# A change to a kernel

A Trainium2 kernel in Tile. Each change is traced through the code before it is run; then its result is given, and at the end why.

## The inputs

From the reference program:

~~~python
kernel_name = 'mk_adj_resnorm_d4_adj_256_9939f9'
~~~

The reference program's inputs, by name, type and shape:

~~~text
x: float32 [3327, 256]
adj: int32 [3327, 3327]
L0_gnn_Wq: float32 [128, 256]
L0_gnn_Wk: float32 [128, 256]
L1_gnn_W: float32 [256, 256]
L1_gnn_a: float32 [512, 1]
L2_gnn_Wq: float32 [256, 256]
L2_gnn_bq: float32 [256]
L2_gnn_Wk: float32 [256, 256]
L2_gnn_bk: float32 [256]
L2_gnn_Wv: float32 [256, 256]
L2_gnn_bv: float32 [256]
L3_gnn_W0: float32 [256, 256]
L3_gnn_W1: float32 [256, 256]
L3_gnn_a1: float32 [512, 1]
L3_gnn_W2: float32 [256, 256]
L3_gnn_a2: float32 [512, 1]
L3_gnn_W3: float32 [256, 256]
L3_gnn_a3: float32 [512, 1]
~~~

## The kernel

This version passes the check below.

~~~python
from collections import deque
from contextlib import ExitStack
import concourse.bass as bass
import concourse.tile as tile
from concourse import bass_isa, mybir
from concourse._compat import with_exitstack
F32 = mybir.dt.float32
I32 = mybir.dt.int32
U8 = mybir.dt.uint8
U16 = mybir.dt.uint16
AF = mybir.ActivationFunctionType
ALU = mybir.AluOpType
AX = mybir.AxisListType
PSUM = bass.MemoryType.PSUM
DRAM = bass.MemoryType.DRAM
P = 128
D = 256
H = 128
LA = 2
CH = 512
ALPHA = 0.01
BETA = 1.0 - ALPHA
LN_EPS = 1e-5
COS_EPS = 1e-4
TINY = 1e-37
MAGIC = 1597463007.0
@with_exitstack
def gnn_stack(ctx: ExitStack, tc: tile.TileContext, a: dict, N: int, out: bass.AP):
    nc = tc.nc
    NT = (N + P - 1) // P
    NP = NT * P
    NB = (NP + CH - 1) // CH
    LASTP = N - (NT - 1) * P
    assert LASTP == P - 1
    def bw(b):
        return min(CH, NP - b * CH)
    def tiles_of(b):
        return range(4 * b, min(4 * b + 4, NT))
    const = ctx.enter_context(tc.tile_pool(name="const", bufs=1))
    big = ctx.enter_context(tc.tile_pool(name="big", bufs=1))
    wts = ctx.enter_context(tc.tile_pool(name="wts", bufs=1))
    cols = ctx.enter_context(tc.tile_pool(name="cols", bufs=2))
    mpool = ctx.enter_context(tc.tile_pool(name="mpool", bufs=2))
    work = ctx.enter_context(tc.tile_pool(name="work", bufs=2))
    dram = ctx.enter_context(tc.tile_pool(name="dram", bufs=1, space=DRAM))
    ps_o = ctx.enter_context(tc.tile_pool(name="ps_o", bufs=5, space=PSUM))
    ps_b = ctx.enter_context(tc.tile_pool(name="ps_b", bufs=3, space=PSUM))
    def bank(name):
        return ps_b.tile([P, CH], F32, tag="pb", name=name)
    engines = mybir.EngineType
    start = tc.manual_schedule(
        engines={engines.PE, engines.Activation, engines.DVE, engines.Pool}
    )
    start.__enter__()
    ones = const.tile([P, P], F32, name="ones")
    nc.vector.memset(ones, 1.0)
    turned = bank("turned")
    for _ in range(8):
        nc.tensor.matmul(turned[:, :P], ones, ones, start=True, stop=True)
    count = const.tile([P, P], F32, name="count")
    nc.vector.memset(count[:, 0:1], 1.0)
    n = 1
    while n < P:
        nc.vector.tensor_scalar(
            count[:, n : 2 * n], count[:, :n], float(n), None, ALU.add
        )
        n *= 2
    part = const.tile([P, P], F32, name="part")
    nc.vector.memset(part, 1.0 / (4 * P))
    for k in range(4):
        nc.tensor.matmul(turned[:, :P], count, part, start=(k == 0), stop=(k == 3))
    ident = const.tile([P, P], F32, name="ident")
    nc.vector.tensor_tensor(ident, turned[:, :P], count, ALU.is_equal)
    ispad = ident[:, P - 1 : P]
    notpad = const.tile([P, 1], F32, name="notpad")
    nc.vector.tensor_scalar(notpad, ispad, -1.0, 1.0, ALU.mult, ALU.add)
    V = [
        [big.tile([P, D + 1], F32, name=f"v{i}_{t}") for t in range(NT)]
        for i in range(2)
    ]
    FT = [big.tile([P, 2, CH], F32, name=f"ft{g}") for g in range(NB)]
    mask_d = [dram.tile([P, NT * bw(b)], U8, name=f"mask_d{b}") for b in range(NB)]
    s_d = [dram.tile([1, bw(b)], F32, name=f"s_d{b}") for b in range(NB)]
    a_d = {k: dram.tile([1, 4 * P], F32, name=f"a_d{k}") for k in ("1", "3a", "3b", "3c")}
    x_d = {
        k: [dram.tile([P, D], F32, name=f"x{k}_d{t}") for t in range(NT)]
        for k in ("2", "3c")
    }
    def load(name, shape, src, pool=wts, tag=None):
        t = pool.tile(shape, F32, tag=tag or name, name=name)
        nc.sync.dma_start(t, src)
        return t
    def load_w(name, pool=wts, tag=None):
        src = a[name].rearrange("(h p) n -> p h n", p=P)
        return load("w_" + name, [P, 2, a[name].shape[1]], src, pool, tag)
    w = {}
    def rsqrt(dst, v, n):
        g = cols.tile([P, n], I32, tag="rs_g", name="rs_g")
        nc.vector.tensor_scalar(g, v.bitcast(I32), -0.5, MAGIC, ALU.mult, ALU.add)
        y = g.bitcast(F32)
        vh = cols.tile([P, n], F32, tag="rs_v", name="rs_v")
        nc.vector.tensor_scalar(vh, v, -0.5, None, ALU.mult)
        for k in range(3):
            q = cols.tile([P, n], F32, tag="rs_q", name="rs_q")
            nc.vector.tensor_tensor(q, y, y, ALU.mult)
            nc.vector.tensor_tensor(q, q, vh, ALU.mult)
            z = dst if k == 2 else cols.tile([P, n], F32, tag="rs_y", name="rs_y")
            nc.vector.scalar_tensor_tensor(z, q, 1.5, y, ALU.add, ALU.mult)
            y = z
    def times(wt, v):
        pr = bank("pr")
        for f in range(2):
            for h in range(2):
                nc.tensor.matmul(
                    pr[:, 2 * f : 2 * f + 2],
                    wt[:, h, f * P : (f + 1) * P],
                    v[:, 2 * h : 2 * h + 2],
                    start=(h == 0),
                    stop=(h == 1),
                )
        return pr[:, :4]
    def gat_rows(key, wt, v):
        c = wts.tile([P, 4], F32, tag="wa", name="wa")
        nc.scalar.copy(
            c.rearrange("p (i f) -> p f i", i=2),
            times(wt, v).rearrange("p (f i) -> p f i", i=2),
        )
        yield
        pr = bank("prt")
        nc.tensor.transpose(pr[:4, :P], c, ident)
        rt = wts.tile([4, P], F32, tag="rt", name="rt")
        nc.scalar.copy(rt, pr[:4, :P])
        nc.sync.dma_start(a_d[key].rearrange("o (c n) -> (o c) n", n=P), rt)
        r = wts.tile([P, 2, D], F32, tag="row_" + key, name="row_" + key)
        nc.sync.dma_start(
            r.rearrange("p i n -> p (i n)"),
            a_d[key].rearrange("o n -> (o n)").partition_broadcast(P),
        )
        w["row_" + key] = r
    def load_a(key):
        return load("a_" + key, [P, 4], a["a_" + key])
    def setup1():
        w["1"] = load_w("l1_w")
        wt = load_w("l1_wt", wts, "scratch0")
        v = load_a("1")
        yield
        yield from gat_rows("1", wt, v)
    def setup2():
        wq = load_w("l2_wq", wts, "scratch1")
        wk = load_w("l2_wk", wts, "scratch2")
        bq = load("bq", [P, 2], a["l2_bq"])
        w["v"] = load_w("l2_wvt")
        bv = wts.tile([P, D], F32, tag="bv", name="bv")
        nc.sync.dma_start(bv, a["l2_bv"].partition_broadcast(P))
        w["bv"] = bv
        yield
        pg = bank("pg")
        for f in range(2):
            for h in range(2):
                nc.tensor.matmul(
                    pg[:, f * D : (f + 1) * D],
                    wq[:, h, f * P : (f + 1) * P],
                    wk[:, h, :],
                    start=(h == 0),
                    stop=(h == 1),
                )
        G = wts.tile([P, 2, D], F32, tag="G", name="G")
        nc.scalar.copy(G.rearrange("p s d -> p (s d)"), pg)
        yield
        pu = bank("pu")
        for f in range(2):
            for h in range(2):
                nc.tensor.matmul(
                    pu[:, f : f + 1],
                    wk[:, h, f * P : (f + 1) * P],
                    bq[:, h : h + 1],
                    start=(h == 0),
                    stop=(h == 1),
                )
        u = wts.tile([P, 2], F32, tag="u", name="u")
        nc.scalar.copy(u, pu[:, :2])
        w["G"], w["u"] = G, u
    def setup3a():
        w0t = load_w("l3_w0t", wts, "scratch1")
        w1 = load_w("l3_w1", wts, "scratch2")
        w1t = load_w("l3_w1t", wts, "scratch0")
        v = load_a("3a")
        yield
        pw = bank("pw")
        for f in range(2):
            for h in range(2):
                nc.tensor.matmul(
                    pw[:, f * D : (f + 1) * D],
                    w0t[:, h, f * P : (f + 1) * P],
                    w1[:, h, :],
                    start=(h == 0),
                    stop=(h == 1),
                )
        w01 = wts.tile([P, 2, D], F32, tag="w01", name="w01")
        nc.scalar.copy(w01.rearrange("p s d -> p (s d)"), pw)
        w["3a"] = w01
        yield
        c = wts.tile([P, 4], F32, tag="w1a", name="w1a")
        nc.scalar.copy(c, times(w1t, v))
        yield
        yield from gat_rows("3a", w0t, c)
    def setup3(key, n):
        w[key] = load_w(f"l3_w{n}")
        wt = load_w(f"l3_w{n}t", wts, "scratch1")
        v = load_a(key)
        yield
        yield from gat_rows(key, wt, v)
    def setups():
        for g in (setup1(), setup2(), setup3a(), setup3("3b", 2), setup3("3c", 3)):
            yield from g
            yield
    xTs = {}
    def load_xT(g):
        wd = bw(g)
        xT = work.tile([P, 2, CH], F32, tag="x4k", name="xT", bufs=2)
        src = a["xT"].rearrange("(h p) n -> p h n", p=P)
        if g == 0:
            for q, c in ((nc.scalar, 0), (nc.sync, D)):
                q.dma_start(xT[:, :, c : c + D], src[:, :, c : c + D])
        else:
            nc.sync.dma_start(xT[:, :, :wd], src[:, :, g * CH : g * CH + wd])
        xTs[g] = xT
    def load_x(g):
        for t in tiles_of(g):
            nc.sync.dma_start(V[0][t][:, :D], a["x"][t * P : (t + 1) * P, :])
    def prep0(g):
        wd = bw(g)
        xT = xTs[g]
        ts_ = tiles_of(g)
        ss = cols.tile([P, 2, 4], F32, tag="ss", name="ss")
        if len(ts_) < 4:
            nc.vector.memset(ss, 1.0)
        qks = []
        def squares(k):
            for i in range(2):
                s = qks[k][:, i * H : (i + 1) * H]
                c = ss[:, i, k : k + 1]
                jk = work.tile([P, H], F32, tag=f"sq{i}", name=f"sq{i}", bufs=1)
                if g < 2 and i == 1:
                    nc.vector.tensor_tensor_reduce(
                        jk, s, s, 1.0, 0.0, ALU.mult, ALU.add, c
                    )
                else:
                    nc.scalar.activation(jk, s, AF.Square, accum_out=c)
        for k, t in enumerate(ts_):
            pm = bank("pqk")
            for h in range(2):
                nc.tensor.matmul(
                    pm[:, : 2 * H],
                    xT[:, h, k * P : (k + 1) * P],
                    w["qk"][:, h, :],
                    start=(h == 0),
                    stop=(h == 1),
                )
            tag, bufs = ("y", 6) if g % 2 else ("qk", 4)
            qk = work.tile([P, 2 * H], F32, tag=tag, name="qk", bufs=bufs)
            if g in (1, 2):
                nc.scalar.copy(qk, pm[:, : 2 * H])
            else:
                nc.vector.tensor_copy(qk, pm[:, : 2 * H])
            qks.append(qk)
            if g == 0:
                squares(k)
        yield
        if g > 0:
            for k in range(len(ts_)):
                squares(k)
            yield
        sf = ss.rearrange("p i k -> p (i k)")
        nc.vector.tensor_scalar(sf, sf, COS_EPS * COS_EPS, None, ALU.max)
        rn = cols.tile([P, 8], F32, tag="rn", name="rn")
        rsqrt(rn, sf, 8)
        if g == 1:
            yield
        for k in range(len(ts_)):
            for i in (1, 0):
                s = qks[k][:, i * H : (i + 1) * H]
                c = rn[:, 4 * i + k : 4 * i + k + 1]
                if i == 0:
                    nc.scalar.mul(s, s, c)
                else:
                    nc.vector.tensor_scalar(s, s, c, None, ALU.mult)
        yield
        for i in (1, 0):
            pt = bank("pqkT")
            for k, t in enumerate(ts_):
                s = qks[k][:, i * H : (i + 1) * H]
                nc.tensor.transpose(pt[:, k * P : (k + 1) * P], s, ident)
            if i == 1 and g == 0:
                nc.vector.tensor_copy(FT[g][:, i, :wd], pt[:, :wd])
            else:
                nc.scalar.copy(FT[g][:, i, :wd], pt[:, :wd])
    masks = {}
    def new_mask(b):
        return mpool.tile([P, NT * CH], U8, tag="mask", name="mask")
    def mask(b, j, n=1):
        wd = bw(b)
        return masks[b][:, j * wd : (j + n) * wd]
    def fetch_mask(b):
        m = new_mask(b)
        nc.sync.dma_start(m[:, : NT * bw(b)], mask_d[b])
        return m
    adj_sum = {}
    stages = {}
    adj_order = deque((b, j) for b in range(NB) for j in range(0, NT, 2))
    def load_adj():
        if not adj_order:
            return
        b, j = adj_order.popleft()
        wd = bw(b)
        st = work.tile([P, 2 * CH], I32, tag="stage", name="stage", bufs=3)
        src = a["adj_a"][b] if wd == CH else a["adj_z"]
        nc.sync.dma_start(st[:, : 2 * wd], src[:, j * wd : (j + 2) * wd])
        stages[b, j] = st
    def take_adj(b, j):
        wd = bw(b)
        st = stages.pop((b, j))[:, : 2 * wd]
        nc.vector.tensor_scalar(mask(b, j, 2), st, 0, None, ALU.is_gt)
        if j == 0:
            adj_sum[b] = st
        elif j == 2:
            acc = work.tile([P, 2 * CH], I32, tag="acc", name="acc", bufs=1)
            acc = acc[:, : 2 * wd]
            nc.vector.tensor_tensor(acc, adj_sum[b], st, ALU.add)
            adj_sum[b] = acc
        else:
            acc = adj_sum[b]
            nc.vector.tensor_tensor(acc, acc, st, ALU.add)
    anyadj = {}
    def sum_adj(b):
        wd = bw(b)
        acc = adj_sum.pop(b)
        af = work.tile([P, CH], F32, tag="e", name="af", bufs=5)
        nc.vector.tensor_tensor(
            af[:, :wd], acc[:, :wd], acc[:, wd : 2 * wd], ALU.add
        )
        n = len(tiles_of(b))
        pa = bank("pasum")
        for k in range(n):
            nc.tensor.transpose(
                pa[:, k * P : (k + 1) * P], af[:, k * P : (k + 1) * P], ident
            )
        am = cols.tile([P, 4], F32, tag="am0", name="am0")
        nc.vector.tensor_reduce(
            am[:, :n], pa[:, :wd].rearrange("p (k q) -> p k q", q=P), AX.X, ALU.add
        )
        nc.vector.tensor_scalar(am[:, :n], am[:, :n], 0.0, 0.5, ALU.is_gt, ALU.mult)
        anyadj[b] = am
    def masked(b, j, t_):
        wd = bw(b)
        e = work.tile([P, CH], F32, tag="e", name="e", bufs=5)
        nc.vector.scalar_tensor_tensor(
            e[:, :wd], t_[:, :wd], 0.0, mask(b, j), ALU.add, ALU.mult
        )
        return e
    def weights0(b, j):
        wd = bw(b)
        if j % 2 == 0:
            take_adj(b, j)
            load_adj()
        ps = bank("ps")
        nc.tensor.matmul(
            ps[:, :wd],
            FT[j // 4][:, 0, (j % 4) * P : (j % 4 + 1) * P],
            FT[b][:, 1, :wd],
            start=True,
            stop=True,
        )
        t_ = work.tile([P, CH], F32, tag="a", name="ex", bufs=3)
        nc.scalar.activation(t_[:, :wd], ps[:, :wd], AF.Exp)
        return masked(b, j, t_)
    gq = {}
    def block2(b):
        wd = bw(b)
        g = work.tile([P, 2, CH], F32, tag="x4k", name="gT", bufs=2)
        for o in range(2):
            pm = bank("pgq")
            for h in range(2):
                nc.tensor.matmul(
                    pm[:, :wd],
                    w["G"][:, h, o * P : (o + 1) * P],
                    FT[b][:, h, :wd],
                    start=(h == 0),
                    stop=(h == 1),
                )
            nc.scalar.activation(
                g[:, o, :wd], pm[:, :wd], AF.Identity, bias=w["u"][:, o : o + 1]
            )
            yield
        gm = cols.tile([P, 2], F32, tag="gm", name="gm")
        nc.vector.tensor_reduce(
            gm, g[:, :, :wd], AX.X, ALU.max, apply_absolute_value=True
        )
        nc.vector.tensor_tensor(gm, gm, gm, ALU.mult)
        g1 = cols.tile([P, 1], F32, tag="g1", name="g1")
        nc.vector.tensor_tensor(g1, gm[:, 0:1], gm[:, 1:2], ALU.add)
        yield
        pn = bank("pn")
        nc.tensor.matmul(pn[:, :1], ones, g1, start=True, stop=True)
        yield
        n2 = cols.tile([P, 1], F32, tag="n2", name="n2")
        nc.vector.tensor_scalar(n2, pn[:, :1], TINY, None, ALU.max)
        off = cols.tile([P, 1], F32, tag="off", name="off")
        rsqrt(off, n2, 1)
        nc.vector.tensor_tensor(off, off, n2, ALU.mult)
        nc.vector.tensor_scalar(off, off, -1.0, 80.0, ALU.mult, ALU.add)
        nc.vector.tensor_scalar(off, off, 0.0, None, ALU.min)
        gq[b] = g, off
    def weights2(b, j):
        wd = bw(b)
        g, off = gq[b]
        ps = bank("ps")
        for h in range(2):
            nc.tensor.matmul(
                ps[:, :wd],
                FT[j // 4][:, h, (j % 4) * P : (j % 4 + 1) * P],
                g[:, h, :wd],
                start=(h == 0),
                stop=(h == 1),
            )
        t_ = work.tile([P, CH], F32, tag="a", name="ex", bufs=3)
        nc.scalar.activation(
            t_[:, :wd], ps[:, :wd], AF.Exp, bias=off, scale=1.0 / D**0.5
        )
        return masked(b, j, t_)
    class Gat:
        def __init__(self, key):
            self.row = w["row_" + key]
            self.sd = cols.tile([P, 2, NT], F32, tag="sd", name="sd")
            self.th = cols.tile([P, NT], F32, tag="th", name="th")
            self.rh = cols.tile([P, NT], F32, tag="rh", name="rh")
            self.nrh = cols.tile([P, NT], F32, tag="nrh", name="nrh")
            self.u = {}
        def scores(self, t, x):
            for i in range(2):
                jk = work.tile([P, D], F32, tag="ejunk", name="ejunk", bufs=2)
                nc.vector.tensor_tensor_reduce(
                    jk,
                    x,
                    self.row[:, i, :],
                    1.0,
                    0.0,
                    ALU.mult,
                    ALU.add,
                    self.sd[:, i, t : t + 1],
                )
        def shift(self, n):
            mx = cols.tile([P, 2], F32, tag="mx", name="mx")
            nc.vector.tensor_reduce(mx, self.sd[:, :, :n], AX.X, ALU.max)
            am = cols.tile([P, 2], F32, tag="am", name="am")
            nc.gpsimd.partition_all_reduce(am, mx, P, bass_isa.ReduceOp.max)
            self.nd = cols.tile([P, 1], F32, tag="nd", name="nd")
            self.nc = cols.tile([P, 1], F32, tag="ncs", name="ncs")
            self.ub = cols.tile([P, 1], F32, tag="ub", name="ub")
            nc.vector.tensor_scalar(self.nd, am[:, 1:2], -BETA, None, ALU.mult)
            nc.vector.tensor_tensor(self.nc, am[:, 0:1], am[:, 1:2], ALU.add)
            nc.vector.tensor_scalar(
                self.nc, self.nc, -BETA, 60.0, ALU.mult, ALU.add
            )
            nc.vector.tensor_scalar(self.nc, self.nc, 0.0, None, ALU.min)
            nc.vector.tensor_tensor(self.ub, self.nc, self.nd, ALU.subtract)
        def keys(self, lo, hi):
            d = self.sd[:, 1, lo:hi]
            nc.scalar.activation(self.th[:, lo:hi], d, AF.Exp, bias=self.nd)
            nc.scalar.activation(
                self.rh[:, lo:hi], d, AF.Exp, bias=self.nc, scale=ALPHA
            )
            nc.vector.tensor_scalar(
                self.nrh[:, lo:hi], self.rh[:, lo:hi], -1.0, None, ALU.mult
            )
        def rows(self, b):
            n = len(tiles_of(b))
            pr = bank("psr")
            nc.tensor.transpose(pr[:n, :P], self.sd[:, 0, 4 * b : 4 * b + n], ident)
            r = cols.tile([4, P], F32, tag="srow", name="srow")
            nc.scalar.copy(r[:n], pr[:n, :P])
            nc.sync.dma_start(s_d[b].rearrange("o (k p) -> (o k) p", p=P), r[:n])
        def block(self, b):
            wd = bw(b)
            u = work.tile([P, CH], F32, tag="u", name="u", bufs=2)
            nc.sync.dma_start(
                u[:, :wd], s_d[b].rearrange("o n -> (o n)").partition_broadcast(P)
            )
            for _ in range(6):
                yield
            nc.scalar.activation(
                u[:, :wd], u[:, :wd], AF.Exp, bias=self.ub, scale=BETA
            )
            self.u[b] = u
        def weights(self, b, j):
            wd = bw(b)
            t_ = work.tile([P, CH], F32, tag="a", name="re", bufs=3)
            nc.scalar.activation(
                t_[:, :wd],
                self.u[b][:, :wd],
                AF.Relu,
                bias=self.nrh[:, j : j + 1],
                scale=self.th[:, j : j + 1],
            )
            e = work.tile([P, CH], F32, tag="e", name="e", bufs=5)
            nc.vector.scalar_tensor_tensor(
                e[:, :wd],
                t_[:, :wd],
                self.rh[:, j : j + 1],
                mask(b, j),
                ALU.add,
                ALU.mult,
            )
            return e
    def turn(x4, n, out):
        half = "p k (n t) -> p t k n"
        pl = work.tile([P, 4, 2, D], U16, tag="x4k", name="planes", bufs=2)
        for t in range(2):
            nc.scalar.copy(pl[:, :n, t, :], x4[:, :n, :].bitcast(U16).rearrange(half, t=2)[:, t])
        yield
        tr = work.tile([P, 16, P], U16, tag="stage", name="turned", bufs=3)
        nc.sync.dma_start_transpose(
            out=tr[:, : 4 * n, :], in_=pl[:, :n].rearrange("p k t n -> p (k t n)")
        )
        for _ in range(3):
            yield
        trv = tr[:, : 4 * n, :].rearrange("p (k t h) i -> p t k h i", t=2, h=2)
        for t in range(2):
            nc.vector.tensor_copy(out(t), trv[:, t])
        yield
    class Sum:
        def __init__(self):
            self.acc = cols.tile([P, D], F32, tag="xsum", name="xsum")
            nc.gpsimd.memset(self.acc, 0.0)
        def add(self, t, x):
            r = LASTP if t == NT - 1 else P
            nc.vector.tensor_tensor(self.acc[:r], self.acc[:r], x[:r], ALU.add)
        def close(self, v):
            pm = bank("pmean")
            nc.tensor.matmul(pm[:, :D], ones, self.acc, start=True, stop=True)
            row = work.tile([P, D], F32, tag="mrow", name="mrow", bufs=1)
            nc.scalar.mul(row, pm[:, :D], 1.0 / N)
            nc.sync.dma_start(v[P - 1 : P, :D], row[P - 1 : P, :])
    def finish(L, b, pos):
        cur, nxt = V[L.i % 2], V[(L.i + 1) % 2]
        ts_ = list(tiles_of(b))
        n = len(ts_)
        wd = bw(b)
        st = cols.tile([P, 4, 2], F32, tag="st", name="st")
        ys = []
        def stats(k):
            bn = cols.tile([P, nc.vector.BN_STATS_DIM], F32, tag="bn", name="bn")
            nc.vector.bn_stats(bn, ys[k])
            nc.vector.bn_aggr(st[:, k, :], bn)
        def follow(ks, vals):
            for k in ks:
                L.sum.add(ts_[k], vals[k])
                if L.gat_next is not None:
                    L.gat_next.scores(ts_[k], vals[k])
        if L.key == "0":
            am = anyadj.pop(b)[:, :n]
            z_ = cols.tile([P, 4], F32, tag="zc", name="zc")
            for k in range(n):
                nc.vector.tensor_scalar(
                    z_[:, k : k + 1], pos[k][:, D : D + 1], TINY, None, ALU.max
                )
            c1 = cols.tile([P, 4], F32, tag="c1", name="c1")
            nc.vector.reciprocal(c1[:, :n], z_[:, :n])
            nc.vector.tensor_tensor(c1[:, :n], c1[:, :n], am, ALU.mult)
            for k in range(n):
                y = work.tile([P, D], F32, tag="y", name="y", bufs=6)
                nc.scalar.mul(y, pos[k][:, :D], c1[:, k : k + 1])
                ys.append(y)
            yield
            z0 = cols.tile([P, 4], F32, tag="z0", name="z0")
            nc.vector.tensor_scalar(z0[:, :n], z_[:, :n], 0.1, None, ALU.is_lt)
            if b == NB - 1:
                nc.vector.tensor_tensor(
                    z0[:, n - 1 : n], z0[:, n - 1 : n], notpad, ALU.mult
                )
            c2 = cols.tile([P, 4], F32, tag="c2", name="c2")
            nc.vector.tensor_scalar(c2[:, :n], am, -1.0, 2.0, ALU.mult, ALU.add)
            for k, t in enumerate(ts_):
                nc.vector.scalar_tensor_tensor(
                    ys[k], cur[t][:, :D], c2[:, k : k + 1], ys[k], ALU.mult, ALU.add
                )
                if k % 2:
                    yield
            pl = bank("plone")
            nc.tensor.transpose(pl[:n, :P], z0[:, :n], ident)
            lone = cols.tile([4, P], U8, tag="lone", name="lone")
            nc.scalar.copy(lone[:n], pl[:n, :P])
            nc.sync.dma_start(mask_d[b], masks[b][:, : NT * wd])
            nc.sync.dma_start(
                mask_d[b][P - 1 : P, (NT - 1) * wd :].rearrange(
                    "o (k p) -> (o k) p", p=P
                ),
                lone[:n],
            )
            for k in range(n):
                stats(k)
                if k % 2:
                    yield
        else:
            p4 = work.tile([P, 4, D], F32, tag="stage", name="p4", bufs=3)
            for k, t in enumerate(ts_):
                ri = cols.tile([P, 1], F32, tag="ri", name="ri", bufs=4)
                nc.vector.tensor_scalar(
                    ri, pos[k][:, D : D + 1], TINY, None, ALU.max
                )
                nc.vector.reciprocal(ri, ri)
                nc.scalar.mul(p4[:, k, :], pos[k][:, :D], ri)
            if L.key in x_d:
                x4 = work.tile([P, 4, D], F32, tag="stage", name="x4", bufs=3)
                xr = [x4[:, k, :] for k in range(4)]
                for k, t in enumerate(ts_):
                    nc.sync.dma_start(xr[k], x_d[L.key][t])
            else:
                xr = [cur[t][:, :D] for t in ts_]
            yield
            es, pTs = {}, {}
            final = L.key == "3c" and b == NB - 1
            if L.key != "2" and not final:
                pT4 = work.tile([P, 4, 2, P], F32, tag="x4k", name="pT4", bufs=2)
                yield from turn(
                    p4,
                    n,
                    lambda t: pT4[:, :n].bitcast(U16).rearrange(
                        "p k h (i t) -> p t k h i", t=2
                    )[:, t],
                )
                pTs = {k: pT4[:, k] for k in range(n)}
            def turned(k):
                pt = bank("ppT")
                for h in range(2):
                    nc.tensor.transpose(
                        pt[:, h * P : (h + 1) * P], p4[:, k, h * P : (h + 1) * P], ident
                    )
                pT = work.tile([P, 2, P], F32, tag="y", name="pT", bufs=6)
                nc.vector.tensor_copy(pT.rearrange("p h n -> p (h n)"), pt[:, :D])
                pTs[k] = pT
            def projected(k):
                if L.key == "2":
                    src = p4[:, k, :]
                else:
                    pm = bank("pproj")
                    pT = pTs.pop(k)
                    for h in range(2):
                        nc.tensor.matmul(
                            pm[:, :D],
                            pT[:, h, :],
                            w[L.w][:, h, :],
                            start=(h == 0),
                            stop=(h == 1),
                        )
                    src = pm[:, :D]
                e = work.tile([P, D], F32, tag="elu_e", name="elu_e", bufs=2)
                nc.vector.tensor_scalar(e, src, 0.0, None, ALU.min)
                nc.scalar.activation(e, e, AF.Exp)
                if L.hidden:
                    y = work.tile([P, D], F32, tag="y", name="z", bufs=6)
                    nc.vector.tensor_scalar(y, src, 0.0, None, ALU.max)
                else:
                    y = work.tile([P, D], F32, tag="y", name="y", bufs=6)
                    nc.vector.scalar_tensor_tensor(
                        y, src, 0.0, xr[k], ALU.max, ALU.add
                    )
                es[k] = e
                ys.append(y)
            def activated(k):
                e, y = es.pop(k), ys[k]
                x = nxt[ts_[k]][:, :D] if L.hidden else y
                nc.vector.scalar_tensor_tensor(x, e, -1.0, y, ALU.add, ALU.add)
                if L.hidden:
                    follow([k], {k: x})
                else:
                    stats(k)
            for p in range(n + 2):
                if p >= 2:
                    activated(p - 2)
                if 1 <= p <= n:
                    projected(p - 1)
                if p < n and final:
                    turned(p)
                if p > 0 or final:
                    yield
        if not L.hidden:
            v = cols.tile([P, 4], F32, tag="var", name="var")
            nc.vector.tensor_scalar(v[:, :n], st[:, :n, 1], LN_EPS, None, ALU.add)
            r = cols.tile([P, 4], F32, tag="rstd", name="rstd")
            rsqrt(r[:, :n], v[:, :n], n)
            yield
            if L.key in ("1", "3c"):
                o4 = work.tile([P, 4, D], F32, tag="stage", name="o4", bufs=3)
                dsts = [o4[:, k, :] for k in range(n)]
            else:
                dsts = [nxt[t][:, :D] for t in ts_]
            for k, t in enumerate(ts_):
                nc.vector.tensor_scalar(
                    dsts[k],
                    ys[k],
                    st[:, k, 0:1],
                    r[:, k : k + 1],
                    ALU.subtract,
                    ALU.mult,
                )
                if L.key == "3c":
                    q = LASTP if t == NT - 1 else P
                    nc.sync.dma_start(out[t * P : t * P + q, :], dsts[k][:q])
                elif L.key in ("1", "2"):
                    nc.sync.dma_start(x_d["2" if L.key == "1" else "3c"][t], dsts[k])
                if k == 1:
                    yield
            if L.key == "3c":
                return
            yield
            if L.key == "1":
                yield from turn(
                    o4,
                    n,
                    lambda t: FT[b].bitcast(U16).rearrange(
                        "p h (k i t) -> p t k h i", k=4, t=2
                    )[:, t, :n],
                )
                for k, t in enumerate(ts_):
                    pm = bank("pv")
                    for h in range(2):
                        nc.tensor.matmul(
                            pm[:, :D],
                            FT[b][:, h, k * P : (k + 1) * P],
                            w["v"][:, h, :],
                            start=(h == 0),
                            stop=(h == 1),
                        )
                    nc.vector.tensor_tensor(nxt[t][:, :D], pm[:, :D], w["bv"], ALU.add)
                    if k % 2:
                        yield
                dsts = [nxt[t][:, :D] for t in ts_]
            for k in range(0, n, 2):
                follow((k, k + 1), dsts)
                yield
        if L.gat_next is not None:
            yield
            L.gat_next.rows(b)
        if b == NB - 1:
            L.sum.close(nxt[NT - 1])
            if L.gat_next is not None:
                L.gat_next.keys(ts_[0], NT)
        elif b == NB - 2 and L.gat_next is not None:
            L.gat_next.shift(ts_[-1] + 1)
            yield
            L.gat_next.keys(0, ts_[-1] + 1)
    class Layer:
        def __init__(self, i, key, gat=False, hidden=False):
            self.i, self.key, self.is_gat, self.hidden = i, key, gat, hidden
            self.w = key
            self.gat = self.gat_next = self.sum = None
    layers = [
        Layer(0, "0"),
        Layer(1, "1", gat=True),
        Layer(2, "2"),
        Layer(3, "3a", gat=True, hidden=True),
        Layer(4, "3b", gat=True, hidden=True),
        Layer(5, "3c", gat=True),
    ]
    pending = deque()
    def advance():
        while pending:
            try:
                next(pending[0])
                return
            except StopIteration:
                pending.popleft()
    def ahead(L, b):
        if L.is_gat:
            yield from L.gat.block(b)
        elif L.key == "2":
            yield from block2(b)
    steps = [(L, b, j) for L in layers for b in range(NB) for j in range(NT)]
    made = deque()
    def make(s):
        if s >= len(steps):
            return
        L, b, j = steps[s]
        if L.is_gat:
            made.append(L.gat.weights(b, j))
        else:
            made.append((weights0 if L.key == "0" else weights2)(b, j))
    for i in range(2):
        for t in range(NT):
            nc.gpsimd.memset(V[i][t][:, D : D + 1], 1.0)
    w["qk"] = load_w("l0_wqk")
    load_xT(0)
    load_xT(1)
    load_adj()
    load_x(0)
    load_adj()
    masks[0] = new_mask(0)
    prep = [prep0(0), prep0(1)]
    next(prep[0])
    next(prep[1])
    next(prep[0])
    next(prep[0], None)
    for s in range(LA):
        make(s)
    prep.pop(0)
    setup = setups()
    pre = iter(())
    for s, (L, b, j) in enumerate(steps):
        last = L.key == "3c"
        first = L.key == "0" and b == 0
        if j == 0:
            pos = [
                ps_o.tile([P, D + 1], F32, tag="po", name="po") for _ in tiles_of(b)
            ]
        if first:
            g, part = (j + 4) // 4, j % 4
            if part == 2 and g + 1 < NB:
                load_x(g + 1)
                if g + 2 < NB:
                    load_xT(g + 2)
                prep.append(prep0(g + 1))
                next(prep[-1])
                if g > 1:
                    next(prep[-1])
                else:
                    next(prep[0])
                    next(prep.pop(0), None)
            if j == 3:
                next(prep[0])
            if g < NB and g > 1 and part < 2:
                next(prep[0], None)
                if part == 1:
                    prep.pop(0)
        if j == 0 and first:
            load_x(1)
            load_xT(2)
            make(s + LA)
            next(prep[0])
        elif j == 1 and first:
            make(s + LA)
            next(prep[0])
        else:
            make(s + LA)
        for k in range(len(pos)):
            nc.tensor.matmul(
                pos[k],
                made[0][:, k * P : (k + 1) * P],
                V[L.i % 2][j],
                start=(j == 0),
                stop=(j == NT - 1),
            )
        made.popleft()
        if s == 3:
            start.__exit__(None, None, None)
        if L.key == "0" and j == NT - 1 - LA:
            sum_adj(b)
        advance()
        if L.key == "0" and b < NB - 1:
            if j == 8:
                masks[b + 1] = new_mask(b + 1)
        elif j == 8 and not (last and b == NB - 1):
            nb = (b + 1) % NB
            masks[nb] = fetch_mask(nb)
        if L.key == "0" and b >= 1 and j % 3 == 1:
            next(setup, None)
        nl, nb = (L, b + 1)
        if nb == NB:
            nl, nb = (None if last else layers[L.i + 1]), 0
        begin = 14
        if j == 20:
            while pending:
                advance()
        if nl is not None and nl.key != "0":
            if j == begin:
                pre = ahead(nl, nb)
            if j >= begin:
                next(pre, None)
        if j == NT - 1:
            if b == 0 and not last:
                nl = layers[L.i + 1]
                L.sum = Sum()
                if nl.is_gat:
                    if nl.key == "1":
                        while "row_1" not in w:
                            next(setup)
                    nl.gat = Gat(nl.key)
                    L.gat_next = nl.gat
            pending.append(finish(L, b, pos))
            advance()
    while pending:
        advance()
def kernel(**inputs):
    import numpy as np
    import concourse.bacc as bacc
    from concourse.bass_utils import run_bass_kernel_spmd
    g = {k: np.asarray(v) for k, v in inputs.items()}
    N = g["x"].shape[0]
    NT = (N + P - 1) // P
    NP = NT * P
    x = np.zeros((NP, D), np.float32)
    x[:N] = g["x"]
    adj = np.zeros((NP, NP), np.int32)
    adj[:N, :N] = g["adj"].T
    nf = NP // CH
    def blocks(cols, n, wd):
        return cols.reshape(NT, P, n, wd).transpose(2, 1, 0, 3).reshape(n, P, NT * wd)
    def acol(v):
        return np.asarray(v).reshape(2, 2, P).transpose(2, 1, 0).reshape(P, 4)
    arrays = {
        "x": x,
        "xT": x.T,
        "adj_a": blocks(adj[:, : nf * CH], nf, CH),
        "adj_z": blocks(adj[:, nf * CH :], 1, NP - nf * CH)[0],
        "l0_wqk": np.concatenate([g["L0_gnn_Wq"].T, g["L0_gnn_Wk"].T], axis=1),
        "l1_w": g["L1_gnn_W"],
        "l1_wt": g["L1_gnn_W"].T,
        "a_1": acol(g["L1_gnn_a"]),
        "l2_wq": g["L2_gnn_Wq"],
        "l2_wk": g["L2_gnn_Wk"],
        "l2_wvt": g["L2_gnn_Wv"].T,
        "l2_bq": g["L2_gnn_bq"].reshape(2, P).T,
        "l2_bv": g["L2_gnn_bv"],
        "l3_w0t": g["L3_gnn_W0"].T,
        "l3_w1": g["L3_gnn_W1"],
        "l3_w1t": g["L3_gnn_W1"].T,
        "a_3a": acol(g["L3_gnn_a1"]),
        "l3_w2": g["L3_gnn_W2"],
        "l3_w2t": g["L3_gnn_W2"].T,
        "a_3b": acol(g["L3_gnn_a2"]),
        "l3_w3": g["L3_gnn_W3"],
        "l3_w3t": g["L3_gnn_W3"].T,
        "a_3c": acol(g["L3_gnn_a3"]),
    }
    arrays = {"in_" + k: np.ascontiguousarray(v) for k, v in arrays.items()}
    nc = bacc.Bacc("TRN2", target_bir_lowering=False, num_devices=1)
    aps = {
        k[3:]: nc.dram_tensor(
            k, v.shape, mybir.dt.from_np(v.dtype), kind="ExternalInput"
        ).ap()
        for k, v in arrays.items()
    }
    o = nc.dram_tensor("out_x", g["x"].shape, F32, kind="ExternalOutput").ap()
    with tile.TileContext(nc) as tc:
        gnn_stack(tc, aps, N, o)
    r = run_bass_kernel_spmd(nc, [arrays], core_ids=[0])
    return r.results[0]["out_x"]
~~~

## The check

Each version is built for the chip and then run in the instruction-level simulator with its race detector on. The run must end, and the outputs must be finite and agree with the reference within bounds. A version can fail by a data race, a semaphore race, a deadlock, NaN or inf, wrong values, a read of memory that it has not written, or a refusal by the build. The simulator fills memory that was never written with NaN and refuses most reads of bytes that still belong to an earlier tile. Tile gives a tile its slot at its first write; tiles of one tag take their slots in the order in which the code first writes them, while other ready work may be reordered; a deadlock over slots is found when the kernel is built. The race detector takes semaphore waits and drains, with what follows from them, as order. Queue order serves between TensorE's matmuls and transposes, except in the row-tile case below; on another engine it does not order a compute instruction's write after an earlier compute instruction's read, whatever the distance. It also counts as data races, when nothing orders them, two engines on one PSUM bank and 32-partition quadrant, reads included; two matmuls from different row tiles of one tiling mode into one bank and quadrant; and two Pool instructions in which different Q7 cores both read or both write the same 16 partitions, the cores being counted from each operand's start partition. A wait on an engine's compute instruction covers its earlier compute instructions. Most reads of SBUF or PSUM bytes last written under another tensor's name are refused, padding included.

## Change 1, to the kernel above

~~~diff
--- before.py
+++ after.py
@@ -71,9 +71,6 @@
         nc.tensor.matmul(turned[:, :P], count, part, start=(k == 0), stop=(k == 3))
     ident = const.tile([P, P], F32, name="ident")
     nc.vector.tensor_tensor(ident, turned[:, :P], count, ALU.is_equal)
-    ispad = ident[:, P - 1 : P]
-    notpad = const.tile([P, 1], F32, name="notpad")
-    nc.vector.tensor_scalar(notpad, ispad, -1.0, 1.0, ALU.mult, ALU.add)
     V = [
         [big.tile([P, D + 1], F32, name=f"v{i}_{t}") for t in range(NT)]
         for i in range(2)
@@ -82,6 +79,7 @@
     mask_d = [dram.tile([P, NT * bw(b)], U8, name=f"mask_d{b}") for b in range(NB)]
     s_d = [dram.tile([1, bw(b)], F32, name=f"s_d{b}") for b in range(NB)]
     a_d = {k: dram.tile([1, 4 * P], F32, name=f"a_d{k}") for k in ("1", "3a", "3b", "3c")}
+    t_d = [dram.tile([P, 4 * H + 1], F32, name=f"t_d{p}") for p in range(NT // 2)]
     x_d = {
         k: [dram.tile([P, D], F32, name=f"x{k}_d{t}") for t in range(NT)]
         for k in ("2", "3c")
@@ -131,7 +129,8 @@
         rt = wts.tile([4, P], F32, tag="rt", name="rt")
         nc.scalar.copy(rt, pr[:4, :P])
         nc.sync.dma_start(a_d[key].rearrange("o (c n) -> (o c) n", n=P), rt)
-        r = wts.tile([P, 2, D], F32, tag="row_" + key, name="row_" + key)
+        tag = {"3b": "row_1", "3c": "row_3a"}.get(key, "row_" + key)
+        r = wts.tile([P, 2, D], F32, tag=tag, name="row_" + key)
         nc.sync.dma_start(
             r.rearrange("p i n -> p (i n)"),
             a_d[key].rearrange("o n -> (o n)").partition_broadcast(P),
@@ -204,14 +203,14 @@
         nc.scalar.copy(c, times(w1t, v))
         yield
         yield from gat_rows("3a", w0t, c)
-    def setup3(key, n):
-        w[key] = load_w(f"l3_w{n}")
+    def setup3(key, n, tag):
+        w[key] = load_w(f"l3_w{n}", wts, tag)
         wt = load_w(f"l3_w{n}t", wts, "scratch1")
         v = load_a(key)
         yield
         yield from gat_rows(key, wt, v)
     def setups():
-        for g in (setup1(), setup2(), setup3a(), setup3("3b", 2), setup3("3c", 3)):
+        for g in (setup1(), setup2(), setup3a()):
             yield from g
             yield
     xTs = {}
@@ -324,7 +323,7 @@
         if j == 0:
             adj_sum[b] = st
         elif j == 2:
-            acc = work.tile([P, 2 * CH], I32, tag="acc", name="acc", bufs=1)
+            acc = work.tile([P, 2 * CH], I32, tag="acc", name="acc", bufs=2)
             acc = acc[:, : 2 * wd]
             nc.vector.tensor_tensor(acc, adj_sum[b], st, ALU.add)
             adj_sum[b] = acc
@@ -512,6 +511,104 @@
                 ALU.mult,
             )
             return e
+    def combine(p, v):
+        b1, b2 = v[2 * p], v[2 * p + 1]
+        b11, b12, b21, b22 = b1[:, H:D], b1[:, :H], b2[:, H:D], b2[:, :H]
+        t = work.tile([P, 4 * H + 1], F32, tag="x4k", name="tsum", bufs=2)
+        t1, t2, t3, t4 = (t[:, c : c + H] for c in (0, H + 1, 2 * H + 1, 3 * H + 1))
+        nc.gpsimd.memset(t[:, H : H + 1], 1.0)
+        nc.vector.tensor_tensor(t1, b12, b11, ALU.subtract)
+        nc.vector.tensor_tensor(t2, b22, t1, ALU.subtract)
+        nc.vector.tensor_tensor(t3, b22, b12, ALU.subtract)
+        nc.vector.tensor_tensor(t4, t2, b21, ALU.subtract)
+        nc.sync.dma_start(t_d[p], t)
+    tsums = {}
+    def fetch_tsum(b, p):
+        t = work.tile([P, 4 * H + 1], F32, tag="tsum", name="tsums", bufs=3)
+        nc.sync.dma_start(t, t_d[p])
+        tsums[b, p] = t
+    def sums2(b, e1, e2):
+        hw = bw(b) // 2
+        x = work.tile([P, 4, D], F32, tag="acc", name="ssum", bufs=2)
+        s1, s2, s3, s4 = (x[:, i, :hw] for i in range(4))
+        e11, e21 = e1[:, :hw], e1[:, hw : 2 * hw]
+        e12, e22 = e2[:, :hw], e2[:, hw : 2 * hw]
+        nc.vector.tensor_tensor(s3, e11, e21, ALU.subtract)
+        nc.vector.tensor_tensor(s1, e21, e22, ALU.add)
+        nc.vector.tensor_tensor(s2, s1, e11, ALU.subtract)
+        nc.vector.tensor_tensor(s4, e12, s2, ALU.subtract)
+        return e11, e12, e22, s1, s2, s3, s4
+    def places(pos, b):
+        o = H + 1
+        m = {
+            1: ((0, 0, o), (0, o, o)),
+            2: ((0, 2 * o, o), (1, 0, o)),
+            5: ((1, o, o), (1, 2 * o, o)),
+            3: ((2, 0, H), (2, H, H)),
+            4: ((2, D, H), (2, D + H, H)),
+            6: ((3, 0, H), (3, H, H)),
+            7: ((3, D, H), (3, D + H, H)),
+        }
+        return {
+            k: [(g, pos[g][:, c : c + n]) for g, c, n in v[: bw(b) // D]]
+            for k, v in m.items()
+        }
+    def products2(pos, b, p, es, v):
+        e11, e12, e22, s1, s2, s3, s4 = es
+        t = tsums.pop((b, p))
+        b1, b2 = v[2 * p], v[2 * p + 1]
+        where = places(pos, b)
+        todo = []
+        for k, x, y in (
+            (1, e11, b1[:, H:]),
+            (2, e12, b2[:, H:]),
+            (4, e22, t[:, 3 * H + 1 :]),
+            (7, s3, t[:, 2 * H + 1 : 3 * H + 1]),
+            (5, s1, t[:, : H + 1]),
+            (6, s2, t[:, H + 1 : 2 * H + 1]),
+            (3, s4, b2[:, :H]),
+        ):
+            for i, (g, o) in enumerate(where[k]):
+                todo.append((g, o, x[:, i * P : (i + 1) * P], y))
+        banks = [t[0] for t in todo]
+        for i, (g, o, x, y) in enumerate(todo):
+            nc.tensor.matmul(
+                o,
+                x,
+                y,
+                start=(p == 0 and g not in banks[:i]),
+                stop=(p == NT // 2 - 1 and g not in banks[i + 1 :]),
+            )
+    def joined2(pos, b, c):
+        w_ = places(pos, b)
+        q = bw(b) // D
+        o = H + 1
+        def both(k):
+            bank_, at, n = {
+                1: (0, 0, o), 5: (1, o, o), 3: (2, 0, H), 4: (2, D, H), 6: (3, 0, H), 7: (3, D, H)
+            }[k]
+            v = pos[bank_][:, at : at + 2 * n].rearrange("p (s n) -> p s n", n=n)
+            return v[:, :q, :H]
+        c11, c12 = c[:, :q, H:], c[:, :q, :H]
+        c21, c22 = c[:, q : 2 * q, H:], c[:, q : 2 * q, :H]
+        add, sub = ALU.add, ALU.subtract
+        z = cols.tile([P, 4], F32, tag="zc", name="zs")
+        for i in range(q):
+            nc.vector.tensor_copy(z[:, i : i + 1], w_[1][i][1][:, H:])
+            nc.vector.tensor_tensor(
+                z[:, i : i + 1], z[:, i : i + 1], w_[2][i][1][:, H:], add
+            )
+            nc.vector.tensor_copy(z[:, q + i : q + i + 1], w_[5][i][1][:, H:])
+        nc.scalar.copy(c22, both(1))
+        for i in range(q):
+            nc.vector.tensor_tensor(c[:, i, H:], c22[:, i], w_[2][i][1][:, :H], add)
+        nc.vector.tensor_tensor(c22, c22, both(6), add)
+        nc.vector.tensor_tensor(c21, c22, both(7), add)
+        nc.vector.tensor_tensor(c12, c22, both(5), add)
+        nc.vector.tensor_tensor(c22, c21, both(5), add)
+        nc.vector.tensor_tensor(c21, c21, both(4), sub)
+        nc.vector.tensor_tensor(c12, c12, both(3), add)
+        return z[:, : 2 * q]
     def turn(x4, n, out):
         half = "p k (n t) -> p t k n"
         pl = work.tile([P, 4, 2, D], U16, tag="x4k", name="planes", bufs=2)
@@ -574,10 +671,6 @@
             yield
             z0 = cols.tile([P, 4], F32, tag="z0", name="z0")
             nc.vector.tensor_scalar(z0[:, :n], z_[:, :n], 0.1, None, ALU.is_lt)
-            if b == NB - 1:
-                nc.vector.tensor_tensor(
-                    z0[:, n - 1 : n], z0[:, n - 1 : n], notpad, ALU.mult
-                )
             c2 = cols.tile([P, 4], F32, tag="c2", name="c2")
             nc.vector.tensor_scalar(c2[:, :n], am, -1.0, 2.0, ALU.mult, ALU.add)
             for k, t in enumerate(ts_):
@@ -603,13 +696,20 @@
                     yield
         else:
             p4 = work.tile([P, 4, D], F32, tag="stage", name="p4", bufs=3)
-            for k, t in enumerate(ts_):
-                ri = cols.tile([P, 1], F32, tag="ri", name="ri", bufs=4)
-                nc.vector.tensor_scalar(
-                    ri, pos[k][:, D : D + 1], TINY, None, ALU.max
-                )
-                nc.vector.reciprocal(ri, ri)
-                nc.scalar.mul(p4[:, k, :], pos[k][:, :D], ri)
+            if L.key == "2":
+                z = joined2(pos, b, p4)
+                nc.vector.tensor_scalar(z, z, TINY, None, ALU.max)
+                nc.vector.reciprocal(z, z)
+                for k in range(n):
+                    nc.scalar.mul(p4[:, k, :], p4[:, k, :], z[:, k : k + 1])
+            else:
+                for k, t in enumerate(ts_):
+                    ri = cols.tile([P, 1], F32, tag="ri", name="ri", bufs=4)
+                    nc.vector.tensor_scalar(
+                        ri, pos[k][:, D : D + 1], TINY, None, ALU.max
+                    )
+                    nc.vector.reciprocal(ri, ri)
+                    nc.scalar.mul(p4[:, k, :], pos[k][:, :D], ri)
             if L.key in x_d:
                 x4 = work.tile([P, 4, D], F32, tag="stage", name="x4", bufs=3)
                 xr = [x4[:, k, :] for k in range(4)]
@@ -735,6 +835,8 @@
                     nc.vector.tensor_tensor(nxt[t][:, :D], pm[:, :D], w["bv"], ALU.add)
                     if k % 2:
                         yield
+                        if b < NB - 1:
+                            combine(t // 2, nxt)
                 dsts = [nxt[t][:, :D] for t in ts_]
             for k in range(0, n, 2):
                 follow((k, k + 1), dsts)
@@ -744,6 +846,9 @@
             L.gat_next.rows(b)
         if b == NB - 1:
             L.sum.close(nxt[NT - 1])
+            if L.key == "1":
+                yield
+                combine(NT // 2 - 1, nxt)
             if L.gat_next is not None:
                 L.gat_next.keys(ts_[0], NT)
         elif b == NB - 2 and L.gat_next is not None:
@@ -782,10 +887,16 @@
         if s >= len(steps):
             return
         L, b, j = steps[s]
+        if L.key == "2" and j % 2 == 0:
+            fetch_tsum(b, j // 2)
         if L.is_gat:
             made.append(L.gat.weights(b, j))
         else:
             made.append((weights0 if L.key == "0" else weights2)(b, j))
+            if L.key == "2" and j % 2:
+                e2, e1 = made.pop(), made.pop()
+                made.append(None)
+                made.append(sums2(b, e1, e2))
     for i in range(2):
         for t in range(NT):
             nc.gpsimd.memset(V[i][t][:, D : D + 1], 1.0)
@@ -810,9 +921,8 @@
         last = L.key == "3c"
         first = L.key == "0" and b == 0
         if j == 0:
-            pos = [
-                ps_o.tile([P, D + 1], F32, tag="po", name="po") for _ in tiles_of(b)
-            ]
+            wo, no = (CH, 4) if L.key == "2" else (D + 1, len(tiles_of(b)))
+            pos = [ps_o.tile([P, wo], F32, tag="po", name="po") for _ in range(no)]
         if first:
             g, part = (j + 4) // 4, j % 4
             if part == 2 and g + 1 < NB:
@@ -842,15 +952,18 @@
             next(prep[0])
         else:
             make(s + LA)
-        for k in range(len(pos)):
-            nc.tensor.matmul(
-                pos[k],
-                made[0][:, k * P : (k + 1) * P],
-                V[L.i % 2][j],
-                start=(j == 0),
-                stop=(j == NT - 1),
-            )
-        made.popleft()
+        es = made.popleft()
+        if L.key != "2":
+            for k in range(len(pos)):
+                nc.tensor.matmul(
+                    pos[k],
+                    es[:, k * P : (k + 1) * P],
+                    V[L.i % 2][j],
+                    start=(j == 0),
+                    stop=(j == NT - 1),
+                )
+        elif j % 2:
+            products2(pos, b, j // 2, es, V[L.i % 2])
         if s == 3:
             start.__exit__(None, None, None)
         if L.key == "0" and j == NT - 1 - LA:
@@ -862,7 +975,12 @@
         elif j == 8 and not (last and b == NB - 1):
             nb = (b + 1) % NB
             masks[nb] = fetch_mask(nb)
-        if L.key == "0" and b >= 1 and j % 3 == 1:
+        if (b, j) == (1, 0):
+            if L.key == "1":
+                setup = setup3("3b", 2, "w_l0_wqk")
+            elif L.key == "3a":
+                setup = setup3("3c", 3, "w_l1_w")
+        if b >= 1 and j % 3 == 1:
             next(setup, None)
         nl, nb = (L, b + 1)
         if nb == NB:
~~~

### Trace

1. Hunks in order.
- `notpad`/`ispad` go.
- DRAM tiles `t_d` [P, 513], one per tile pair.
- Rows "3b"/"3c" take tags `row_1`/`row_3a`.
- `setup3` gets a tag and leaves `setups()`.
- Tag `acc` gets 2 bufs.
- New `combine`, `fetch_tsum`, `sums2`, `places`, `products2`, `joined2`: tags `x4k`, `tsum` (3), `acc`, `zc`, and the `po` banks.
- `z0` is no longer multiplied for the pad.
- Layer 2's finish uses `joined2`.
- `combine` is called in layer 1's finish.
- `make`, the allocation of `pos` and the product loop change for layer 2.
- `setup` restarts at (1,0) of layers 1 and 3a.

2. Shapes. `LASTP == P - 1`, the pairwise adjacency loads, a non-empty `adj_z`, and tests at j 14 and 20 force NT to be even, not a multiple of 4, above 20. N is 3327 by the printed shape of `x`, so NT is 26; 22 is run too where it matters. The last block has n=2, wd=256.

3. Algebra. With A = e (targets by sources), S1=A21+A22, S2=S1-A11, S3=A11-A21, S4=A12-S2; B11 is `b1[:, H:D]`, and T1..T4 match Winograd's form. The products pair (e11,B11), (e12,B21), (S4,B22), (e22,T4), (S1,T1), (S2,T2), (S3,T3). `joined2` forms P1+P2, U2=P1+P6, U3=U2+P7, then C12=U2+P5+P3, C22=U3+P5, C21=U3-P4. Each agrees, and halves go to `c[..., H:]` and `c[..., :H]` as B was split.

4. Sums. `b1[:, H:]` is 129 wide with the ones column last; `t[:, : H + 1]` ends with the memset column. So z is e11+e12 for the first half and S1 for the second: no cancellation in a divisor.

5. Banks. Bank 0 holds 3×129=387 columns, bank 1 387, banks 2 and 3 512: each is 2 KiB at most. Are several groups in one bank safe? `start=(p == 0 and g not in banks[:i])` raises the flag once per bank. For q=2 the order of banks is 0,0,0,1,2,2,3,3,1,1,3,3,2,2; later regions find clear bits and overwrite, which the Trainium skill's PSUM page gives as an allowed idiom for disjoint columns. For q=1 only segment 0 is written, and `v[:, :q, :H]` reads only that. Each `tensor_tensor` has one PSUM input, the other in SBUF.

6. The `made` queue. Even j appends e; odd j pops both, appends None and the sums. The main loop pops None on even j and calls `products2` on odd j. At most two pairs live: 4 of 5 `e` slots, 2 of 2 `acc` slots. At the layer boundary, layer 1's last e sits in front and is not popped.

7. Is `t_d[p]` written before `fetch_tsum(0, p)` is traced? For blocks before the last, `combine(t // 2, nxt)` runs in layer 1's finish, flushed at j=20 of the following block; fetch of p=0 comes at j=NT-2 of the last block. For the last pair, yields of finish with n=2: 1, turn to 6, pipeline to 9, then 10, 11, 12, turn to 17, 18, 19, then the new yield 20. Next 1 falls at j=NT-1, next m+2 at j=m, so `combine(NT // 2 - 1, nxt)` falls at j=19. The fetch is traced at j=NT-4. With NT=22 that is 18, too early; with NT=26 it is 22, after the write.

8. Which NT? N=3327 (Citeseer's size) satisfies the assertion with 26 tiles: 26×128-1. N=2815 would give 22 tiles, but `x` is printed as [3327, 256]. The rest is taken with 26.

9. `x4k` has 2 slots. g0 is written at j=14 of layer 1's last block, g1 at j=14 of layer 2's block 0, and the last `tsum` at j=19, so it waits for g0. Does g0's release need it? g0's last readers are weights2(0,25), traced at j=23. These need pb banks, `a` slots and, through them, `e` slots freed by products p=8 to 10, whose sums came earlier. Nothing among them reads `t_d[12]`; other ready work may pass the blocked combine. The wait costs time but makes no cycle. g2 follows in order.

10. Tags reused. `row_1` last serves layer 0's finishes, flushed by j=20 of layer 1's block 0; the 3b row is written in block 1. `row_3a` last serves layer 2's finishes, likewise over before 3c's setup. `w_l0_wqk` is used only in `prep0`; `w_l1_w` last in layer 1's finish. `setups()` needs about a dozen nexts and gets 9 per block in layer 0 from block 1 on, so it is exhausted before replacement. `Gat("3b")` is built at the end of layer 3a's block 0, after its row.

11. Space, padding to 32 bytes, NT=26. const 2048; V 52×1056=54912; FT 28672; wts 20480+1024+512+256=22272; masks 26624; work 65536+3×2080=71776; cols 6208. Total 212512 against about 212,800: about 300 left. It fits, narrowly.

12. Pad. With `notpad` gone, the pad target's `z0` is 1, so the pad attends to itself from layer 1 on. Harmful? Its row is replaced by the mean in `close`, and `LASTP` keeps it out of the sum and the output. It also keeps z positive, so rounding residue in `joined2` is never divided by TINY.

13. Rounding. Differences of exps lose accuracy relative to the largest in a pair, in fp32; layer-normed inputs and moderate logits make that about 1e-6 of the sums. The bounds are not printed.

14. `combine` for the last pair follows `L.sum.close`, so the row DMA to `V[0][25]` precedes its reads by Tile's tracking. The `x4k` tile is written in full, column H by the memset, before its DMA.

15. Weighing: the riskiest new access is the fetch of the last `t_d`, closed by the flush `while pending: advance()` at j=20 if NT is 26. Space and rounding are narrower concerns. The forecast is a pass.

Verdict before the run: it passes the check (chance of passing: 77 in 100).

### Result

The version passed the check. It also gave the right result on a Trainium2 chip.

## Why change 1 passed

A near version produced NaN or inf:

~~~text
NonfiniteError: bn_10515 has 2 nonfinite elements, 0.26041666666666663%
~~~

From that version to this one:

~~~diff
--- before.py
+++ after.py
@@ -72,7 +72,4 @@
     ident = const.tile([P, P], F32, name="ident")
     nc.vector.tensor_tensor(ident, turned[:, :P], count, ALU.is_equal)
-    ispad = ident[:, P - 1 : P]
-    notpad = const.tile([P, 1], F32, name="notpad")
-    nc.vector.tensor_scalar(notpad, ispad, -1.0, 1.0, ALU.mult, ALU.add)
     V = [
         [big.tile([P, D + 1], F32, name=f"v{i}_{t}") for t in range(NT)]
@@ -675,8 +672,4 @@
             z0 = cols.tile([P, 4], F32, tag="z0", name="z0")
             nc.vector.tensor_scalar(z0[:, :n], z_[:, :n], 0.1, None, ALU.is_lt)
-            if b == NB - 1:
-                nc.vector.tensor_tensor(
-                    z0[:, n - 1 : n], z0[:, n - 1 : n], notpad, ALU.mult
-                )
             c2 = cols.tile([P, 4], F32, tag="c2", name="c2")
             nc.vector.tensor_scalar(c2[:, :n], am, -1.0, 2.0, ALU.mult, ALU.add)
~~~

The weakest place is the pad target, row `P - 1` of the last tile. Its adjacency is all zero. Unless its `lone` entry is set, its `e21` and `e22` in layer 2 are zero, but `joined2` forms the halves of its row as P1+P6+P7-P4 and P1+P6+P7+P5, with `s3` = e11, `s2` = -e11 and P4 = P5 = 0. In fp32 that leaves a rounding residue. Its divisor comes from `s1` = e21+e22, exactly 0, so `nc.vector.tensor_scalar(z, z, TINY, None, ALU.max)` and `reciprocal` would scale the residue by 1e37.

The near version kept `z0[:, n - 1 : n], notpad, ALU.mult`, which clears the pad's `lone` entry and so its whole mask column. A residue of 1e-7 would become 1e30, whose square overflows in `bn_stats`. The message fits: 2 of 128×6 = 768 elements of `bn` is 0.2604%. Likely they belong to the pad row; the message names no partition.

Without `notpad`, `is_lt` leaves the pad's `z0` at 1, and `lone[:n]` lets it attend to the pad source, so its divisor is positive. `close` replaces the row and `LASTP` keeps it out of sum and output.

The passing kernel had `notpad` too. There direct products of zero weights gave exact zeros, and 0×1e37 is 0. The cause follows from the code and from the only lines that differ; the message fits it but names neither layer nor row.

The trace in hindsight. Step 12 decided it: it saw that the pad's self-attention "keeps z positive, so rounding residue in `joined2` is never divided by TINY". That is the near version's failure.

Step 15 is false in "closed by the flush `while pending: advance()` at j=20": by step 7's own count, which recounts correctly, the last `combine` is traced by the `advance()` at j=19, and the flush then finds nothing left.

Step 8's 26 tiles follow from N=3327, the first dimension of `x` in the printed inputs. Step 13 rested on assumed logits and unprinted bounds. The pass settles the rounding, the space (212512 bytes recounts for 26 tiles) and the slot wait of step 9.

To carry over. When direct products are replaced by a scheme of sums and differences, look for rows whose result and divisor were both exactly zero: a floor such as `TINY` under the divisor is harmless only while the numerator stays exactly zero.
